# Early gather of two chunks of hi rows during the quantised product phase, with new PSUM bank assignment and a moved SBUF layout

A Trainium2 kernel in raw Bass, reviewed for correctness before it was run.

## The reference

~~~python
import numpy as np
import jax
import jax.numpy as jnp
def _softmax(x, axis=-1):
    return jax.nn.softmax(x, axis=axis)
def _gelu(x):
    return jax.nn.gelu(x, approximate=True)
def _silu(x):
    return jax.nn.silu(x)
def _sigmoid(x):
    return jax.nn.sigmoid(x)
def _layernorm(x, axis=-1, eps=1e-05):
    m = jnp.mean(x, axis=axis, keepdims=True)
    v = jnp.var(x, axis=axis, keepdims=True)
    return (x - m) / jnp.sqrt(v + eps)
def _scatter_add(tgt, idx, src, axis=0):
    return tgt.at[idx].add(src)
def _segment_sum(src, seg, n):
    return jax.ops.segment_sum(src, seg, n)
kernel_name = 'mk_adaln_ffn_d2_seqx_r8_7a10b1'
def setup_inputs(seed: int=0):
    np.random.seed(seed)
    _w = jnp.asarray
    def _rec_inputs():
        import jax
        import jax.numpy as jnp
        _rk = jax.random.key(seed)
        x = -0.0002071 + 1 * jax.random.normal(jax.random.fold_in(_rk, 1), (128, 32, 128), jnp.float32)
        _lenS = 32 - jax.random.randint(jax.random.fold_in(_rk, 7), (128,), 0, max(1, 32 // 4) + 1, jnp.int32)
        _lenS2 = 32 - jax.random.randint(jax.random.fold_in(_rk, 8), (128,), 0, max(1, 32 // 4) + 1, jnp.int32)
        cond_8 = jax.random.uniform(jax.random.fold_in(_rk, 11), (128, 8), jnp.float32, 0.0, 0.983423)
        return (x, cond_8)
    x, cond_8 = _rec_inputs()
    def _L0_cond_setup():
        import jax, jax.numpy as jnp
        import numpy as np
        R = 16
        ALPHA = 32.0
        SCALING = ALPHA / R
        key = jax.random.key(seed)
        ks = jax.random.split(key, 6)
        B, T, C, O, E = (16, 1500, 128, 128, 8)
        x = jax.random.normal(ks[0], (B, T, C), dtype=jnp.float32)
        w = jax.random.uniform(ks[1], (B, E), dtype=jnp.float32)
        W_base = jax.random.normal(ks[2], (O, C), dtype=jnp.float32) * 0.02
        b_base = jax.random.normal(ks[3], (O,), dtype=jnp.float32) * 0.02
        As = jax.random.normal(ks[4], (E, R, C), dtype=jnp.float32) * 0.02
        Bs = jax.random.normal(ks[5], (E, O, R), dtype=jnp.float32) * 0.02
        return {'x': x, 'w': w, 'W_base': W_base, 'b_base': b_base, 'As': As, 'Bs': Bs}
    _L0_cond_all = _L0_cond_setup()
    _L0_cond_in = {k: v for k, v in _L0_cond_all.items() if k in ('W_base', 'b_base', 'As', 'Bs')}
    del _L0_cond_all
    def _L0_ffn_setup():
        import jax, jax.numpy as jnp
        import numpy as np
        EPS = 1e-05
        THRESHOLD = 0.7
        QMAX = 127.0
        def _fake_quant_act(x):
            scale = jnp.maximum(jnp.max(jnp.abs(x)), 1e-08) / QMAX
            q = jnp.round(jnp.clip(x / scale, -QMAX, QMAX)) * scale
            return x + jax.lax.stop_gradient(q - x)
        def _ternary_quant_weight(w):
            absw = jnp.abs(w)
            delta = THRESHOLD * jnp.mean(absw)
            mask = (absw > delta).astype(w.dtype)
            alpha = jnp.sum(absw * mask) / jnp.maximum(jnp.sum(mask), 1.0)
            wq = alpha * jnp.sign(w) * mask
            return w + jax.lax.stop_gradient(wq - w)
        key = jax.random.key(seed)
        k1, k2 = jax.random.split(key)
        B, S, D_IN, D_OUT = (4, 1024, 128, 128)
        x = jax.random.normal(k1, (B, S, D_IN), dtype=jnp.float32)
        weight = jax.random.normal(k2, (D_OUT, D_IN), dtype=jnp.float32) * np.sqrt(2.0 / D_IN)
        gamma = jnp.ones((D_IN,), dtype=jnp.float32)
        beta = jnp.zeros((D_IN,), dtype=jnp.float32)
        return {'x': x, 'weight': weight, 'gamma': gamma, 'beta': beta}
    _L0_ffn_all = _L0_ffn_setup()
    _L0_ffn_in = {k: v for k, v in _L0_ffn_all.items() if k in ('weight', 'gamma', 'beta')}
    del _L0_ffn_all
    def _L1_cond_setup():
        import jax, jax.numpy as jnp
        import numpy as np
        TOP_K = 2
        NUM_MOE_LAYERS = 12
        def _gemma_mlp(x, gate_w, up_w, down_w):
            g = jnp.einsum('bsh,hi->bsi', x, gate_w)
            u = jnp.einsum('bsh,hi->bsi', x, up_w)
            return jnp.einsum('bsi,ih->bsh', jax.nn.gelu(g, approximate=True) * u, down_w)
        key = jax.random.key(seed)
        ks = jax.random.split(key, 8)
        B, S, H, I, E = (32, 32, 128, 512, 8)
        std = 0.02
        return {'x': jax.random.normal(ks[0], (B, S, H), jnp.float32), 'router_logits': jax.random.normal(ks[1], (B, E), jnp.float32), 'skill_gate': jax.random.normal(ks[2], (E, H, I), jnp.float32) * std, 'skill_up': jax.random.normal(ks[3], (E, H, I), jnp.float32) * std, 'skill_down': jax.random.normal(ks[4], (E, I, H), jnp.float32) * std, 'shared_gate': jax.random.normal(ks[5], (H, I), jnp.float32) * std, 'shared_up': jax.random.normal(ks[6], (H, I), jnp.float32) * std, 'shared_down': jax.random.normal(ks[7], (I, H), jnp.float32) * std}
    _L1_cond_all = _L1_cond_setup()
    _L1_cond_in = {k: v for k, v in _L1_cond_all.items() if k in ('skill_gate', 'skill_up', 'skill_down', 'shared_gate', 'shared_up', 'shared_down')}
    del _L1_cond_all
    def _L1_ffn_setup():
        import jax, jax.numpy as jnp
        import numpy as np
        BLOCK = 32
        W_BITS = 4
        ACT_BITS = 16
        def act_qdq(x):
            qmax = 2.0 ** (ACT_BITS - 1) - 1.0
            scale = jnp.maximum(jnp.max(jnp.abs(x)) / qmax, 1e-12)
            return jnp.clip(jnp.round(x / scale), -qmax - 1.0, qmax) * scale
        def fixed_qdq_u16(x):
            scale = 1.0 / 65536.0
            return jnp.clip(jnp.round(x / scale), 0.0, 65535.0) * scale
        def lpbq_dequant(w):
            O, I = w.shape
            qmax = 2.0 ** (W_BITS - 1) - 1.0
            wb = w.reshape(O, I // BLOCK, BLOCK)
            s = jnp.maximum(jnp.max(jnp.abs(wb), axis=-1, keepdims=True) / qmax, 1e-12)
            wq = jnp.clip(jnp.round(wb / s), -qmax - 1.0, qmax) * s
            return wq.reshape(O, I)
        key = jax.random.key(seed)
        k1, k2, k3, k4 = jax.random.split(key, 4)
        B, S, H, I = (2, 512, 128, 384)
        x = jax.random.normal(k1, (B, S, H), jnp.float32)
        w_gate = jax.random.normal(k2, (I, H), jnp.float32) * 0.02
        w_up = jax.random.normal(k3, (I, H), jnp.float32) * 0.02
        w_down = jax.random.normal(k4, (H, I), jnp.float32) * 0.02
        return {'x': x, 'w_gate': w_gate, 'w_up': w_up, 'w_down': w_down}
    _L1_ffn_all = _L1_ffn_setup()
    _L1_ffn_in = {k: v for k, v in _L1_ffn_all.items() if k in ('w_gate', 'w_up', 'w_down')}
    del _L1_ffn_all
    return {'x': x, 'cond_8': cond_8, 'L0_cond_W_base': _L0_cond_in['W_base'], 'L0_cond_b_base': _L0_cond_in['b_base'], 'L0_cond_As': _L0_cond_in['As'], 'L0_cond_Bs': _L0_cond_in['Bs'], 'L0_ffn_weight': _L0_ffn_in['weight'], 'L0_ffn_gamma': _L0_ffn_in['gamma'], 'L0_ffn_beta': _L0_ffn_in['beta'], 'L1_cond_skill_gate': _L1_cond_in['skill_gate'], 'L1_cond_skill_up': _L1_cond_in['skill_up'], 'L1_cond_skill_down': _L1_cond_in['skill_down'], 'L1_cond_shared_gate': _L1_cond_in['shared_gate'], 'L1_cond_shared_up': _L1_cond_in['shared_up'], 'L1_cond_shared_down': _L1_cond_in['shared_down'], 'L1_ffn_w_gate': _L1_ffn_in['w_gate'], 'L1_ffn_w_up': _L1_ffn_in['w_up'], 'L1_ffn_w_down': _L1_ffn_in['w_down']}
def reference(x, cond_8, L0_cond_W_base, L0_cond_b_base, L0_cond_As, L0_cond_Bs, L0_ffn_weight, L0_ffn_gamma, L0_ffn_beta, L1_cond_skill_gate, L1_cond_skill_up, L1_cond_skill_down, L1_cond_shared_gate, L1_cond_shared_up, L1_cond_shared_down, L1_ffn_w_gate, L1_ffn_w_up, L1_ffn_w_down):
    import jax
    import jax.numpy as jnp
    def _L0_cond_ref(x, w, W_base, b_base, As, Bs):
        import jax, jax.numpy as jnp
        import numpy as np
        R = 16
        ALPHA = 32.0
        SCALING = ALPHA / R
        out = jnp.einsum('btc,oc->bto', x, W_base) + b_base
        h = jnp.einsum('btc,erc->bter', x, As)
        lora = jnp.einsum('bter,eor,be->bto', h, Bs, w)
        return out + lora * SCALING
    def _L0_ffn_ref(x, weight, gamma, beta):
        import jax, jax.numpy as jnp
        import numpy as np
        EPS = 1e-05
        THRESHOLD = 0.7
        QMAX = 127.0
        def _fake_quant_act(x):
            scale = jnp.maximum(jnp.max(jnp.abs(x)), 1e-08) / QMAX
            q = jnp.round(jnp.clip(x / scale, -QMAX, QMAX)) * scale
            return x + jax.lax.stop_gradient(q - x)
        def _ternary_quant_weight(w):
            absw = jnp.abs(w)
            delta = THRESHOLD * jnp.mean(absw)
            mask = (absw > delta).astype(w.dtype)
            alpha = jnp.sum(absw * mask) / jnp.maximum(jnp.sum(mask), 1.0)
            wq = alpha * jnp.sign(w) * mask
            return w + jax.lax.stop_gradient(wq - w)
        mu = jnp.mean(x, axis=-1, keepdims=True)
        var = jnp.mean(jnp.square(x - mu), axis=-1, keepdims=True)
        xn = (x - mu) * jax.lax.rsqrt(var + EPS) * gamma + beta
        xq = _fake_quant_act(xn)
        wq = _ternary_quant_weight(weight)
        return jnp.einsum('bsi,oi->bso', xq, wq)
    def _L1_cond_ref(x, router_logits, skill_gate, skill_up, skill_down, shared_gate, shared_up, shared_down):
        import jax, jax.numpy as jnp
        import numpy as np
        TOP_K = 2
        NUM_MOE_LAYERS = 12
        def _gemma_mlp(x, gate_w, up_w, down_w):
            g = jnp.einsum('bsh,hi->bsi', x, gate_w)
            u = jnp.einsum('bsh,hi->bsi', x, up_w)
            return jnp.einsum('bsi,ih->bsh', jax.nn.gelu(g, approximate=True) * u, down_w)
        B = x.shape[0]
        E = skill_gate.shape[0]
        rw = jax.nn.softmax(router_logits.astype(jnp.float32), axis=-1)
        w, sel = jax.lax.top_k(rw, TOP_K)
        w = w / w.sum(axis=-1, keepdims=True)
        w = w.astype(x.dtype)
        scale = 1.0 / NUM_MOE_LAYERS
        w = scale * w + (1.0 - scale) * jax.lax.stop_gradient(w)
        dense_w = jnp.zeros((B, E), x.dtype).at[jnp.arange(B)[:, None], sel].add(w)
        def step(acc, params):
            g, u, d, we = params
            return (acc + we[:, None, None] * _gemma_mlp(x, g, u, d), None)
        out, _ = jax.lax.scan(step, jnp.zeros_like(x), (skill_gate, skill_up, skill_down, dense_w.T))
        out = out + _gemma_mlp(x, shared_gate, shared_up, shared_down)
        return out
    def _L1_ffn_ref(x, w_gate, w_up, w_down):
        import jax, jax.numpy as jnp
        import numpy as np
        BLOCK = 32
        W_BITS = 4
        ACT_BITS = 16
        def act_qdq(x):
            qmax = 2.0 ** (ACT_BITS - 1) - 1.0
            scale = jnp.maximum(jnp.max(jnp.abs(x)) / qmax, 1e-12)
            return jnp.clip(jnp.round(x / scale), -qmax - 1.0, qmax) * scale
        def fixed_qdq_u16(x):
            scale = 1.0 / 65536.0
            return jnp.clip(jnp.round(x / scale), 0.0, 65535.0) * scale
        def lpbq_dequant(w):
            O, I = w.shape
            qmax = 2.0 ** (W_BITS - 1) - 1.0
            wb = w.reshape(O, I // BLOCK, BLOCK)
            s = jnp.maximum(jnp.max(jnp.abs(wb), axis=-1, keepdims=True) / qmax, 1e-12)
            wq = jnp.clip(jnp.round(wb / s), -qmax - 1.0, qmax) * s
            return wq.reshape(O, I)
        x = act_qdq(x)
        up = act_qdq(x @ lpbq_dequant(w_up).T)
        gate = act_qdq(x @ lpbq_dequant(w_gate).T)
        sig = fixed_qdq_u16(jax.nn.sigmoid(gate))
        gate = act_qdq(gate * sig)
        o = act_qdq(gate * up)
        return o @ lpbq_dequant(w_down).T
    x = x + _L0_ffn_ref(_L0_cond_ref(x, cond_8, L0_cond_W_base, L0_cond_b_base, L0_cond_As, L0_cond_Bs), L0_ffn_weight, L0_ffn_gamma, L0_ffn_beta)
    x = x + _L1_ffn_ref(_L1_cond_ref(x, cond_8, L1_cond_skill_gate, L1_cond_skill_up, L1_cond_skill_down, L1_cond_shared_gate, L1_cond_shared_up, L1_cond_shared_down), L1_ffn_w_gate, L1_ffn_w_up, L1_ffn_w_down)
    return x
_drawn_inputs = setup_inputs
def setup_inputs(seed=0):
    import zlib
    import numpy as np
    out = dict(_drawn_inputs(seed))
    spreads = {'L0_ffn_gamma': (1.0, 0.2), 'L0_ffn_beta': (0.0, 0.1)}
    factors = {}
    for name, (base, spread) in spreads.items():
        noise = np.random.default_rng([zlib.crc32(name.encode()), seed]).standard_normal(out[name].shape)
        drawn = base * np.exp(spread * noise) if base else spread * noise
        out[name] = jnp.asarray(drawn.astype(out[name].dtype))
    for name, factor in factors.items():
        out[name] = (out[name] * factor).astype(out[name].dtype)
    return out
~~~

## The kernel before

This version passed the check below.

Parts that the change does not touch are left out, as marked.

~~~python
from contextlib import ExitStack
import concourse.bass as bass
from concourse import mybir
F32 = mybir.dt.float32
F32R = mybir.dt.float32r
BF16 = mybir.dt.bfloat16
I32 = mybir.dt.int32
I16 = mybir.dt.int16
U16 = mybir.dt.uint16
U32 = mybir.dt.uint32
ALU = mybir.AluOpType
ACT = mybir.ActivationFunctionType
X = mybir.AxisListType.X
ADD, SUB, MUL = ALU.add, ALU.subtract, ALU.mult
RADD = bass.bass_isa.ReduceOp.add
RMAX = bass.bass_isa.ReduceOp.max
T = 32
E = 8
NT = 70
NSLOT = 288
CH = 18
RM = 12582912.0
EARLY = 3
class Queue:
    def __init__(self, sem):
        self.sem, self.n, self.items = sem, 0, []
    def do(self, fn, *waits, sig=True):
        self.n += bool(sig)
        self.items.append((waits, fn, self.sem if sig else None, 1))
        return (self.sem, self.n)
    def dma(self, fn, sem, count, *waits):
        self.items.append((waits, fn, sem, 16))
        return (sem, 16 * count)
    def wait(self, *waits):
        self.items.append((waits, None, None, 0))
    def emit(self, eng):
        seen = {}
        for waits, fn, sem, by in self.items:
            for s, v in waits:
                if v > seen.get(s.name, 0):
                    eng.wait_ge(s, v)
                    seen[s.name] = v
            if fn is not None:
                ins = fn(eng)
                if sem is not None:
                    ins.then_inc(sem, by)
def program(nc, x, cond, Wb, bb, As, Bs, fw, gamma, beta, sg, su, sd, hg, hu, hd, wg, wu, wd, out):
    ctx = ExitStack()
    with ctx:
        base = 16512
        off = [base]
        def at(name, shape, dt, o=None):
            n = 2 if dt in (BF16, I16, U16) else 4
            for d in shape[1:]:
                n *= d
# ... lines 56 to 59 left out
            assert o + n <= 229344, (name, o + n)
            return nc.alloc_sbuf_tensor_at(name, shape, dt, offset=o)
        def sem(name):
            return ctx.enter_context(nc.semaphore(name))
        ps = ctx.enter_context(nc.psum_tensor("ps", [128, 4096], F32))
        bank = [ps[:, 512 * i:512 * i + 512] for i in range(8)]
        X1h = at("X1h", [128, T, 128], F32R)
        X1l = at("X1l", [128, T, 128], F32R)
        identF = at("identF", [128, 128], F32)
        identR = at("identR", [128, 128], F32R)
        WQ = at("WQ", [128, 9, 128], F32)
        Pm = at("Pm", [128, NSLOT], F32R)
        S = at("S", [128, 192], F32)
        S4 = at("S4", [128, 48], F32)
# ... lines 74 to 76 left out
        WMh = [at(f"WMh{m}", [128, E * 512], F32R) for m in range(2)]
        WMl = [at(f"WMl{m}", [128, E * 512], F32R) for m in range(2)]
        WD = at("WD", [128, 2, E * 512], F32R)
        RB = off[0]
        xin = at("xin", [128, T, 128], F32)
        xnT = at("xnT", [128, T * 128], F32)
        xTh = at("xTh", [128, 3, 512], F32R)
        xTl = at("xTl", [128, 3, 512], F32R)
        hs = at("hs", [128, 512], F32)
        hTh = at("hTh", [128, 2, 512], F32R)
        hTl = at("hTl", [128, 2, 512], F32R)
        xn = at("xn", [128, 2, 512], F32)
        zs = at("zs", [128, 512], F32)
        stg = at("stg", [128, 4, 512], F32)
        WbTh = at("WbTh", [128, 128], F32R)
        WbTl = at("WbTl", [128, 128], F32R)
        AsTh = at("AsTh", [128, 128], F32R)
        AsTl = at("AsTl", [128, 128], F32R)
        BTh = at("BTh", [128, 128], F32R)
        BTl = at("BTl", [128, 128], F32R)
        w2T = at("w2T", [128, 128], F32)
        tern = at("tern", [128, 128], BF16)
        qT = at("qT", [128, T * 128], BF16, RB + 32768)
        o = RB + 16384
        wbr = at("wbr", [128, 128], F32, o)
        asr = at("asr", [128, 128], F32, o + 512)
        bsr = at("bsr", [128, 128], F32, o + 1024)
        w2r = at("w2r", [128, 128], F32, o + 1536)
        o += 8192
        fwr = at("fwr", [128, 128], F32, o)
        tneg = at("tneg", [128, 128], F32, o + 512)
        tpos = at("tpos", [128, 128], F32, o + 1024)
        tsc = at("tsc", [128, 128], F32, o + 1536)
        ones = at("ones", [128, 128], F32, o + 2048)
        tri = at("tri", [128, 128], F32, o + 2560)
        iof = at("iof", [128, NSLOT], F32, o + 3072)
        tmpP = at("tmpP", [128, NSLOT], F32, o + 4224)
        ioi = at("ioi", [128, NSLOT], I32, o + 5376)
        etF = at("etF", [1, 72], F32, o + 6528)
        ST = at("ST", [128, 2, 52], F32, o + 7168)
        o = RB
        XW = CH * 128
        xg = [[at("xgh0", [128, XW], F32R, o + 40960), at("xgh1", [128, XW], F32R, o)],
              [at("xgl0", [128, XW], F32R, o + 50176), at("xgl1", [128, XW], F32R, o + 9216)]]
        Hb = at("Hb", [128, 2, 512], F32, o + 18432)
        HTh = at("HTh", [128, 2, 512], F32R, o + 22528)
        HTl = at("HTl", [128, 2, 512], F32R, o + 26624)
        Gb = at("Gb", [128, 2, 512], F32, o + 30720)
        Yb = at("Yb", [128, 4, 128], F32, o + 34816)
        stgB = at("stgB", [128, 2, 512], F32, o + 36864)
        SHh = [at(f"SHh{m}", [128, 512], F32R, o + 59392 + 2048 * m) for m in range(2)]
        SHl = [at(f"SHl{m}", [128, 512], F32R, o + 63488 + 2048 * m) for m in range(2)]
        SD = at("SD", [128, 2, 512], F32R, o + 67584)
        C = at("C", [128, T, 128], F32, R1)
        G0 = at("G0", [128, T, 128], F32, R1 + 16384)
        G1 = at("G1", [128, T, 128], F32, R1 + 32768)
        HSh = at("HSh", [128, 2, 4, 512], F32R, R1 + 49152)
        HSl = at("HSl", [128, 2, 4, 512], F32R, R1 + 65536)
        HbS = at("HbS", [128, 4, 512], F32, R1 + 81920)
        XCh = at("XCh", [128, 4096], F32R, R1 + 16384)
        XCl = at("XCl", [128, 4096], F32R, R1 + 32768)
        U = at("U", [128, 3, 4096], F32, R1 + 49152)
        G = at("G", [128, 3, 4096], F32, RB)
        WFh = at("WFh", [128, 6, 128], F32R, RB + 49152)
        WFl = at("WFl", [128, 6, 128], F32R, RB + 52224)
        WFd = at("WFd", [128, 3, 2, 128], F32R, RB + 55296)
        ob = at("ob", [128, 4, 512], F32, RB + 58368)
        tS = at("tS", [128, 4, 1024], F32, R1)
        C_i = at("C_i", [128, 4096], I16, RB + 40960)
        U_i = at("U_i", [128, 3 * 4096], I16, R1 + 49152)
        G_i = at("G_i", [128, 3 * 4096], I16, R1 + 16384)
        t_i = at("t_i", [128, 4, 1024], U16, R1 + 40960)
        UF = at("UF", [128, 6, 1024], F32, R1 + 73728)
        O_i = at("O_i", [128, 3, 4096], I16, R1 + 49152)
        Oh = at("Oh", [128, 3, 4096], F32R, RB)
        Ol = at("Ol", [128, 3, 4096], F32R, R1)
        yscr = nc.dram_tensor("yscr", (4 * NT, 4096), F32, kind="Internal").ap()
        pe, act, dve, pool, sp = (Queue(sem(n)) for n in ("s_pe", "s_act", "s_dve", "s_pool", "s_sp"))
        def tr(o_, i_, id_):
            return lambda e: e.transpose(o_, i_, id_)
        def mm(o_, l, r, start, stop):
            return lambda e: e.matmul(o_, l, r, start=start, stop=stop, skip_group_check=True)
        def cp(o_, i_):
            return lambda e: e.tensor_copy(o_, i_)
        def acp(o_, i_, func=ACT.Copy, **kw):
            return lambda e: e.activation(o_, i_, func, **kw)
        def tt(o_, a, b, op):
            return lambda e: e.tensor_tensor(o_, a, b, op)
        def ts(o_, a, s1, s2, op0, op1=ALU.bypass):
            return lambda e: e.tensor_scalar(o_, a, s1, s2, op0, op1)
        def stt(o_, a, s, b, op0, op1):
            return lambda e: e.scalar_tensor_tensor(out=o_, in0=a, scalar=s, in1=b, op0=op0, op1=op1)
        def red(o_, i_, op, absv=False):
            return lambda e: e.tensor_reduce(o_, i_, X, op, apply_absolute_value=absv)
        def split(src, hi, lo, *waits, free=()):
            a = act.do(acp(hi, src), *waits, *free)
            return a, dve.do(tt(lo, src, hi.bitcast(F32), SUB), a, *waits, *free)
        s_in = [sem(f"s_in{i}") for i in range(8)]
        s_stg = [sem(f"s_stg{i}") for i in range(4)]
        l_x, l_stg, stg_free = [], {}, {}
        def load_w(n):
            e_, m, b = n // 3, n % 3, n % 4
            src = (sg, su, sd)[m][e_]
            dst = stg[:, b, :]
            if m == 2:
                src, dst = src.rearrange("(c p) h -> p c h", p=128), dst.rearrange("p (c h) -> p c h", c=4)
            l_stg[n] = sp.dma(lambda e: e.dma_start(dst, src), s_stg[b], n // 4 + 1, *opt(stg_free, n - 4))
        def opt(d, k):
            return (d[k],) if k in d else ()
        l_cond = act.dma(lambda e: e.dma_start(S[:, 0:8], cond), s_in[0], 1)
        act.dma(lambda e: e.dma_start(asr[:, :], As.rearrange("e r c -> (e r) c")), s_in[1], 1)
        act.dma(lambda e: e.dma_start(bsr[:, :].rearrange("o (e r) -> o e r", e=E), Bs.rearrange("e o r -> o e r")), s_in[1], 2)
        l_w0 = act.dma(lambda e: e.dma_start(wbr[:, :], Wb), s_in[1], 3)
        def load_x(j):
            k = sem(f"s_x{j}")
            l_x.append(sp.dma(lambda e, j=j: e.dma_start(xin[:, 8 * j:8 * j + 8, :], x[:, 8 * j:8 * j + 8, :]), k, 1))
        load_x(0)
        load_w(0)
# ... lines 195 to 213 left out
        def split_w(count):
            nonlocal nw
            for n in range(nw, min(nw + count, 3 * E)):
                e_, m, b = n // 3, n % 3, n % 4
                ws = slice(512 * e_, 512 * e_ + 512)
                hi, lo = ((WMh[m][:, ws], WMl[m][:, ws]) if m < 2 else (WD[:, 0, ws], WD[:, 1, ws]))
                if n % 3 == 2 and n > 4:
                    a = pool.do(ts(hi, stg[:, b, :], 1.0, 0.0, MUL, ADD), l_stg[n])
                else:
                    a = act.do(acp(hi, stg[:, b, :]), l_stg[n])
                stg_free[n] = pool.do(tt(lo, stg[:, b, :], hi.bitcast(F32), SUB), a)
# ... lines 225 to 228 left out
        def route():
            b = dve.do(lambda e: e.tensor_reduce(S[:, 12:13], S[:, 0:8], X, ALU.max, negate=True), l_cond)
            c_e = act.do(acp(S[:, 16:24], S[:, 0:8], ACT.Exp, bias=S[:, 12:13], scale=1.0, accum_out=S[:, 13:14]), b)
            a = dve.do(ts(w2r[:, :].rearrange("b (e r) -> b e r", e=E),
                          S[:, 0:8].rearrange("b (e a) -> b e a", a=1).broadcast_to([128, E, 16]), 2.0, None, MUL), l_cond)
            p_ = pe.do(tr(bank[6][:, 384:512], w2r[:, :], identF[:, :]), a, k_id)
            tok["w2"] = dve.do(cp(w2T[:, :], bank[6][:, 384:512]), p_)
            d_ = dve.do(lambda e: e.reciprocal(S[:, 14:15], S[:, 13:14]), c_e)
            dve.do(cp(identR[:, :], identF[:, :]), k_id)
            tok["idR"] = (dve.sem, dve.n)
            d_ = dve.do(ts(S[:, 16:24], S[:, 16:24], S[:, 14:15], None, MUL), d_)
            a = dve.do(cp(iof[:, :], ioi[:, :]), k_io8)
            d_ = dve.do(lambda e: e.max(S[:, 24:32], S[:, 16:24]), d_)
            yield
            d_i = dve.do(lambda e: e.max_index(sidx[:, :], S[:, 24:32], S[:, 16:24]), d_)
            d_ = dve.do(tt(S[:, 32:33], S[:, 24:25], S[:, 25:26], ADD), d_)
            dve.do(cp(S[:, 40:42], sidx[:, 0:2]), d_i)
            d_ = dve.do(lambda e: e.reciprocal(S[:, 33:34], S[:, 32:33]), d_)
            d2 = (dve.sem, dve.n - 1)
            dve.do(ts(S[:, 48:56], iof[:, 0:8], S[:, 40:41], None, ALU.is_equal), d2)
            d_ = dve.do(ts(S[:, 34:36], S[:, 24:26], S[:, 33:34], None, MUL), d_)
            d3 = dve.do(ts(S[:, 56:64], iof[:, 0:8], S[:, 41:42], None, ALU.is_equal), d2)
            d_ = dve.do(ts(S[:, 36:38], S[:, 34:36], 1.0 - 1.0 / 12, None, MUL), d_)
            d4 = dve.do(tt(S[:, 64:72], S[:, 48:56], S[:, 56:64], ADD), d3)
            tok["w01"] = dve.do(stt(S[:, 38:40], S[:, 34:36], 1.0 / 12, S[:, 36:38], MUL, ADD), d_)
            pe.do(mm(bank[6][:, 0:8], tri[:, :], S[:, 64:72], True, True), d4, k_tri, sig=False)
            p_ = pe.do(mm(bank[6][:, 8:16], ones[:, :], S[:, 64:72], True, True))
            yield
            dve.do(cp(S[:, 72:80], bank[6][:, 0:8]), p_)
            d_ = dve.do(ts(S[:, 80:88], bank[6][:, 8:16], 0.25, 0.375, MUL, ADD), p_)
            yield
            d_ = dve.do(ts(S[:, 80:88], S[:, 80:88], RM, RM, ADD, SUB), d_)
            yield
            d_ = dve.do(cp(S[:, 88:96], S[:, 80:88]), d_)
            yield
            for i in range(1, E):
# ... lines 265 to 268 left out
            yield
            d_ = dve.do(stt(S[:, 96:104], S[:, 96:104], 4.0, S[:, 72:80], MUL, ADD), d_)
            for i in range(1, E - 1):
                yield
                d5 = dve.do(stt(etF[:, :], iof[0:1, 0:72], S[0:1, 88 + i:89 + i], etF[:, :], ALU.is_ge, ADD), d5)
                if i < 3:
                    k = 48 if i == 1 else 56
                    d_ = dve.do(tt(S[:, k:k + 8], S[:, k:k + 8], S[:, 96:104], MUL), d_)
                if i == 3:
# ... lines 278 to 307 left out
            p_ = pe.do(tr(bank[6][:, 128:256], tpos[:, :], identF[:, :]))
            d_ = dve.do(ts(S[:, 140:141], bank[6][:, 18:19], 1.0, None, ALU.max), p_)
            tok["tern"] = dve.do(cp(tern[:, :], bank[6][:, 128:256]), p_)
            yield
            d_ = dve.do(lambda e: e.reciprocal(S[:, 141:142], S[:, 140:141]), d_)
            yield
            tok["alpha"] = dve.do(tt(S[:, 142:143], S[:, 141:142], bank[6][:, 19:20], MUL), d_)
        routing = route()
        def fill(k=1):
# ... lines 317 to 320 left out
        RMC, NRM = S4[:, 36:37], S4[:, 37:38]
        fill(1)
        split_w(1)
        pe.do(tr(bank[7][:, 0:128], wbr[:, :], identF[:, :]), l_w0, k_id, sig=False)
        pe.do(tr(bank[7][:, 128:256], asr[:, :], identF[:, :]), sig=False)
        p_ = pe.do(tr(bank[7][:, 256:384], bsr[:, :], identF[:, :]))
        d_ws, a_ws = None, {}
        small = ((WbTh, WbTl), (AsTh, AsTl), (BTh, BTl))
        for i, (h_, l_) in enumerate(small):
            a_ws[i] = act.do(acp(h_[:, :], bank[7][:, 128 * i:128 * i + 128]), p_)
        fill(1)
        for i, (h_, l_) in enumerate(small):
            d_ws = dve.do(tt(l_[:, :], bank[7][:, 128 * i:128 * i + 128], h_[:, :].bitcast(F32), SUB), a_ws[2])
        A0, A1, AZ, A2, A3 = (bank[0], bank[1]), bank[2], bank[3], (bank[4], bank[7]), bank[5]
        a_xh, d_xl, d_hs, a_hh, k_hl, p_h, p_z = {}, {}, {}, {}, {}, {}, {}
        a_zs, p_n, d_st, a_xn, p_s, a_x3, d_red = {}, {}, {}, {}, {}, {}, {}
        def root(v, a):
# ... lines 338 to 346 left out
            yield
            tok["st"] = dve.do(stt(v[:, 48:52], v[:, 24:28], -0.5, v[:, 44:48], MUL, MUL), d_)
        none = iter(())
        for n in range(13):
            if n < 8:
                for t in range(4):
                    p_ = pe.do(tr(A0[n % 2][:, 128 * t:128 * t + 128], xin[:, 4 * n + t, :], identF[:, :]),
                               l_x[n // 2], k_id, *opt(d_xl, n - 2), sig=(t == 3))
                a_xh[n] = act.do(acp(xTh[:, n % 3, :], A0[n % 2]), p_, *opt(p_z, n - 3))
            rt = none
            if 0 <= n - 4 < 8:
# ... lines 358 to 361 left out
            if 0 <= j < 8:
                pe.do(mm(A1, AsTh[:, :], xTh[:, j % 3, :], True, False), a_xh[j], d_ws, a_ws[1], *opt(d_hs, j - 1), sig=False)
                pe.do(mm(A1, AsTl[:, :], xTh[:, j % 3, :], False, False), sig=False)
                p_h[j] = pe.do(mm(A1, AsTh[:, :], xTl[:, j % 3, :], False, True), d_xl[j])
            j = n - 3
            if 0 <= j < 8:
                a_zs[j] = act.do(acp(zs[:, :], AZ, ACT.Identity, bias=S[:, 143:144]), p_z[j], l_fw, *opt(p_n, j - 1))
                Z = A2[j % 2]
                for t in range(4):
                    p_n[j] = pe.do(tr(Z[:, 128 * t:128 * t + 128], zs[:, 128 * t:128 * t + 128], identF[:, :]),
                                   a_zs[j], *opt(a_xn, j - 2), sig=(t == 3))
            next(rt, None)
            j = n - 1
            if 0 <= j < 8:
                d_hs[j] = dve.do(tt(hs[:, :].rearrange("p (t b) -> p t b", t=4), A1.rearrange("p (t b) -> p t b", t=4),
                                    w2T[:, :].rearrange("p (a b) -> p a b", a=1).broadcast_to([128, 4, 128]), MUL),
                                 p_h[j], tok["w2"], *opt(k_hl, j - 1))
                a_hh[j] = act.do(acp(hTh[:, j % 2, :], hs[:, :]), d_hs[j], *opt(p_z, j - 2))
                k_hl[j] = pool.do(tt(hTl[:, j % 2, :], hs[:, :], hTh[:, j % 2, :].bitcast(F32), SUB), a_hh[j])
            if n < 8:
                d_xl[n] = dve.do(tt(xTl[:, n % 3, :], A0[n % 2], xTh[:, n % 3, :].bitcast(F32), SUB), a_xh[n], *opt(p_z, n - 3))
            split_w((0, 0, 1, 1, 1, 1, 1, 1, 1, 1, 2, 2, 0)[n])
            next(rt, None)
            j = n - 3
            if 0 <= j < 8:
                Z, v = A2[j % 2], ST[:, j % 2, :]
                w = v[:, 0:24].rearrange("p (t k) -> p k t", k=6)
                for t in range(4):
                    dve.do(lambda e, t=t, v=v, Z=Z: e.bn_stats(v[:, 6 * t:6 * t + 6], Z[:, 128 * t:128 * t + 128]),
                           p_n[j], *opt(a_xn, j - 2))
                    last = (dve.sem, dve.n)
                    next(rt, None)
                fill(1)
# ... lines 395 to 401 left out
            if 0 <= j < 8:
                for t in range(4):
                    p_s[j] = pe.do(tr(A3[:, 128 * t:128 * t + 128], xn[:, j % 2, 128 * t:128 * t + 128], identF[:, :]),
                                   a_xn[j], *opt(a_x3, j - 1), sig=(t == 3))
                late = (tok["P"], tok["et"], tok["alpha"]) if j >= 4 else ()
                a_x3[j] = act.do(acp(xnT[:, 512 * j:512 * j + 512], A3, ACT.Identity, scale=S[:, 8:9], bias=S[:, 9:10]),
                                 p_s[j], l_fw, *late, d_ws)
            j = n - 2
            if 0 <= j < 8:
                b = j % 3
                pe.do(mm(AZ, WbTh[:, :], xTh[:, b, :], True, False), *opt(a_zs, j - 1), sig=False)
                pe.do(mm(AZ, WbTl[:, :], xTh[:, b, :], False, False), sig=False)
                pe.do(mm(AZ, WbTh[:, :], xTl[:, b, :], False, False), sig=False)
                pe.do(mm(AZ, BTh[:, :], hTh[:, j % 2, :], False, False), a_hh[j], sig=False)
                pe.do(mm(AZ, BTl[:, :], hTh[:, j % 2, :], False, False), sig=False)
                p_z[j] = pe.do(mm(AZ, BTh[:, :], hTl[:, j % 2, :], False, True), k_hl[j])
            j = n - 5
            if 0 <= j - 1 < 8:
                d_red[j - 1] = dve.do(red(S[:, 183 + j:184 + j], xnT[:, 512 * j - 512:512 * j], ALU.max, True), a_x3[j - 1])
            fill(2)
            j = n - 3
            if 0 <= j < 8:
                d0 = dve.do(stt(v[:, 36:40], v[:, 32:36], 1.0 / 32, v[:, 28:32], MUL, ADD), d0, d1)
            fill(1)
            if 0 <= j < 8:
                d_st[j] = dve.do(ts(v[:, 40:44], v[:, 36:40], 0.25, 1e-5, MUL, ADD), d0)
            fill(2)
            j = n - 4
            if 0 <= j < 8:
                Z, v = A2[j % 2], ST[:, j % 2, :]
                for t in range(4):
                    a_xn[j] = act.do(acp(xn[:, j % 2, 128 * t:128 * t + 128], Z[:, 128 * t:128 * t + 128], ACT.Identity,
                                         scale=v[:, 44 + t:45 + t], bias=v[:, 48 + t:49 + t]), tok["st"], *opt(p_s, j - 2))
            split_w((1, 1, 1, 1, 1, 1, 1, 1, 1, 1, 1, 0, 0)[n])
            if n == 4:
                sp.dma(lambda e: e.dma_start(WQ[:, 0:3, :], wu.rearrange("(k p) h -> p k h", p=128)), s_in[3], 1)
                sp.dma(lambda e: e.dma_start(WQ[:, 3:6, :], wg.rearrange("(k p) h -> p k h", p=128)), s_in[3], 2)
                l_r9 = sp.dma(lambda e: e.dma_start(WQ[:, 6:9, :], wd.rearrange("p (k i) -> p k i", k=3)), s_in[3], 3)
        fill(100)
        d_red[7] = dve.do(red(S[:, 191:192], xnT[:, 3584:4096], ALU.max, True), a_x3[7])
        act.do(acp(S[:, 11:12], S[:, 13:14], ACT.Gelu_apprx_tanh))
        k_wm = (pool.sem, pool.n)
        a_wm = (act.sem, act.n)
        d_w01, d_sidx, d_P, d_et, d_idR = tok["w01"], tok["sidx"], tok["P"], tok["et"], tok["idR"]
        d_ = dve.do(red(S[:, 180:181], S[:, 184:192], ALU.max), d_red[7])
        def allmax(src, dst, d_):
            return pool.do(lambda e: e.partition_all_reduce(dst, src, 128, RMAX), d_)
        k_ = allmax(S[:, 180:181], S[:, 181:182], d_)
        d_ = dve.do(ts(S[:, 182:183], S[:, 181:182], 1e-8, 1.0 / 127, ALU.max, MUL), k_)
        dve.do(lambda e: e.reciprocal(S[:, 183:184], S[:, 182:183]), d_)
        d_sa = dve.do(tt(S[:, 180:181], S[:, 182:183], S[:, 142:143], MUL), d_)
        a_q, p_q, d_q, x_h, x_l, d_qt = {}, {}, {}, {}, {}, {}
        lastA = (pe.sem, pe.n), (act.sem, act.n)
        bx = 0
        fbx = {4: (), 5: (), 6: (), 7: ()}
        got = {("m", 0): []}
        def quant(j):
            c = slice(512 * j, 512 * j + 512)
            a_q[j] = act.do(acp(xnT[:, c], xnT[:, c], ACT.Identity, scale=S[:, 183:184], bias=RMC), d_sa, d_rm)
            d_qt[j] = dve.do(ts(qT[:, c], xnT[:, c], RM, None, SUB), a_q[j], *lastA)
        def product(j):
            c = slice(512 * j, 512 * j + 512)
            for t in range(4):
                p_ = pe.do(mm(bank[j % 4][:, 128 * t:128 * t + 128], qT[:, c][:, 128 * t:128 * t + 128], tern[:, :],
                              True, True), d_qt[j], *opt(d_q, j - 4), sig=(t == 3))
            p_q[j] = p_
        def add_x(j):
            xj = xin[:, 4 * j:4 * j + 4, :].rearrange("p t c -> p (t c)")
            xh = X1h[:, 4 * j:4 * j + 4, :].rearrange("p t c -> p (t c)")
            xl = X1l[:, 4 * j:4 * j + 4, :].rearrange("p t c -> p (t c)")
            d_q[j] = dve.do(stt(xj, bank[j % 4], S[:, 180:181], xj, MUL, ADD), p_q[j])
            x_h[j] = act.do(acp(xh, xj), d_q[j])
            x_l[j] = pool.do(tt(xl, xj, xh.bitcast(F32), SUB), x_h[j])
        def early(j, part):
            nonlocal bx
            k = 4 + bx % 4
            bx += 1
            src = (X1h, X1l)[part]
            for t in range(4):
                p_ = pe.do(mm(bank[k][:, 72 * t:72 * t + 72], src[:, 4 * j + t, :], Pm[:, 0:72], True, True),
                           (x_h, x_l)[part][j], *fbx[k], *lastA, d_P, sig=(t == 3))
            o_ = xg[part][0][:, :].rearrange("p (s t) -> p t s", t=T)[:, 4 * j:4 * j + 4, :]
            i_ = bank[k][:, 0:288].rearrange("p (t s) -> p t s", s=72)
            d_ = dve.do(cp(o_, i_), p_, *lastA) if part else act.do(acp(o_, i_), p_, *lastA)
            fbx[k] = (d_,)
            got[("m", 0)].append(d_)
        reg = {}
        def expert_of(i):
            def ld(e):
                reg[i] = e.value_load(etI[0:1, i:i + 1], min_val=0, max_val=7 * 512)
            pe.items.append(((d_et,), ld, None, 0))
        expert_of(0)
        for j in range(13):
            if j < 8:
                quant(j)
            if 1 <= j < 9:
                product(j - 1)
            if 2 <= j < 10:
                add_x(j - 2)
            if 3 <= j < 11:
                early(j - 3, 0)
            if 5 <= j:
                early(j - 5, 1)
        part1 = [(pool.sem, pool.n), (dve.sem, dve.n), (act.sem, act.n), (pe.sem, pe.n)]
        s_sh = [sem(f"s_sh{k}") for k in range(2)]
        k_s = {}
        for m in range(3):
            dst, src = stgB[:, m % 2, :], (hg, hu, hd)[m]
            if m == 2:
                dst, src = dst.rearrange("p (c h) -> p c h", c=4), src.rearrange("(c p) h -> p c h", p=128)
            l = sp.dma(lambda e, dst=dst, src=src: e.dma_start(dst, src), s_sh[m % 2], m // 2 + 1, *part1, *opt(k_s, m - 2))
            hi, lo = (SHh[m][:, :], SHl[m][:, :]) if m < 2 else (SD[:, 0, :], SD[:, 1, :])
            a = pool.do(ts(hi, stgB[:, m % 2, :], 1.0, 0.0, MUL, ADD), l, *part1)
            k_s[m] = pool.do(tt(lo, stgB[:, m % 2, :], hi.bitcast(F32), SUB), a)
        k_sh = k_s[2]
        def four_bits():
            Sb = S4[:, 0:36]
            w9 = WQ[:, :, :].rearrange("p k (q i) -> p (k q) i", i=32)
            def wide(c):
                return c.rearrange("p (q a) -> p q a", a=1).broadcast_to([128, 36, 32])
            d_ = dve.do(lambda e: e.tensor_reduce(Sb, w9, X, ALU.max, apply_absolute_value=True), l_r9)
            yield
            d_ = dve.do(ts(Sb, Sb, 1.0 / 7.0, 1e-12, MUL, ALU.max), d_)
            yield
            d_ = dve.do(lambda e: e.reciprocal(S[:, 104:140], Sb), d_)
            yield
            d_ = dve.do(tt(w9, w9, wide(S[:, 104:140]), MUL), d_)
            yield
            d_ = dve.do(ts(WQ[:, :, :], WQ[:, :, :], RM, RM, ADD, SUB), d_)
            yield
            tok["wq"] = dve.do(tt(w9, w9, wide(Sb), MUL), d_)
        BG, BU, BT, BY, BX = (bank[0], bank[1]), (bank[2], bank[3]), (bank[4], bank[5]), bank[6], bank[7]
        fG, fU, fT, fY, fX = [(), ()], [(), ()], [(), ()], (), ()
        fxg = [(), ()]
        bits = four_bits()
        fH, fHT, fYb = [(), ()], [(), ()], [(), (), (), ()]
        first = tuple(part1)
        units = {("m", c): [(p, t0, min(7, T - t0)) for t0 in range(0, T, 7) for p in range(2)] for c in range(1, 4)}
        units.update({("s", j): [(0, 4 * j, 4), (1, 4 * j, 4)] for j in range(8)})
        def gather(key):
            nonlocal fX
            kind, c = key
            part, t0, nt = units[key].pop(0)
            src = (X1h, X1l)[part]
            half = c % 2 if kind == "m" else c // 4
            dst = xg[part][half]
            w = 4 * CH if kind == "m" else 128
            for t in range(nt):
                rhs = Pm[:, w * c:w * c + w] if kind == "m" else identR[:, :]
                p_ = pe.do(mm(BX[:, w * t:w * t + w], src[:, t0 + t, :], rhs, True, True), *first, *fX, d_P, d_idR,
                           sig=(t == nt - 1))
            if kind == "m":
                o_ = dst.rearrange("p (s t) -> p t s", t=T)[:, t0:t0 + nt, :]
            else:
                o_ = dst[:, 512 * (c % 4):512 * (c % 4) + 512].rearrange("p (t s) -> p t s", s=128)
            a = act.do(acp(o_, BX[:, 0:w * nt].rearrange("p (t s) -> p t s", s=w)), p_, *first, *fxg[half])
            fX = (a,)
            got.setdefault(key, []).append(a)
        d_h, s_ht = {}, {}
        def gu(i):
            b = i % 2
            c, k = i // CH, i % CH
            xh, xl = (xg[p][c % 2][:, 128 * k:128 * k + 128] for p in range(2))
            pe.wait(*got[("m", c)], k_wm, a_wm, d_et, *fG[b], *fU[b], *first)
            if i:
                expert_of(i)
            for m, B in ((0, BG[b]), (1, BU[b])):
                pe.do(lambda e, B=B, m=m: e.matmul(B, xh, WMh[m][:, bass.ds(reg[i], 512)], start=True, stop=False), sig=False)
                pe.do(lambda e, B=B, m=m: e.matmul(B, xh, WMl[m][:, bass.ds(reg[i], 512)], start=False, stop=False), sig=False)
                p_ = pe.do(lambda e, B=B, m=m: e.matmul(B, xl, WMh[m][:, bass.ds(reg[i], 512)], start=False, stop=True))
                if m == 0:
                    a = act.do(acp(Gb[:, b, :], B, ACT.Gelu_apprx_tanh), p_, *opt(d_h, i - 2), *first)
                    fG[b] = (a,)
            d_h[i] = dve.do(tt(Hb[:, b, :], Gb[:, b, :], BU[b], MUL), p_, a, *fH[b])
            fU[b] = (d_h[i],)
            if i + 1 == NT or k == CH - 1:
                fxg[c % 2] = (p_,)
        def turn(i):
            b = i % 2
            for q in range(4):
# ... lines 582 to 586 left out
            fT[b] = (s_ht[i],)
        s_y = [sem(f"s_y{k}") for k in range(4)]
        y_tok = [None] * 4
        def down(i):
            nonlocal fY
            b = i % 2
            out_ = BY[:, 0:256].rearrange("p (a n) -> p a n", a=2)
# ... lines 594 to 609 left out
        def shared_up(n):
            j, q, b = n // 4, n % 4, n % 2
            xs = slice(512 * (j % 4), 512 * (j % 4) + 512)
            xh, xl = (xg[p][j // 4][:, xs] for p in range(2))
            ws = slice(128 * q, 128 * q + 128)
            for m, B in ((0, BG[b]), (1, BU[b])):
                pe.do(mm(B, SHh[m][:, ws], xh, True, False), *got[("s", j)], k_sh, *(fG[b], fU[b])[m], sig=False)
                pe.do(mm(B, SHl[m][:, ws], xh, False, False), sig=False)
                p_up[n] = pe.do(mm(B, SHh[m][:, ws], xl, False, True))
                if m == 0:
                    a_up[n] = act.do(acp(Gb[:, b, :], B, ACT.Gelu_apprx_tanh), p_up[n], *opt(d_hb, n - 2),
                                     *opt(d_h, NT - 1), *opt(d_h, NT - 2))
                    fG[b] = (a_up[n],)
        for i in range(NT + 2):
# ... lines 624 to 634 left out
            if nxt[1] < 4:
                if units[nxt]:
                    gather(nxt)
            elif i < NT:
                for j in range(4):
                    if units[("s", j)]:
                        gather(("s", j))
                        break
        moe_done = ((pe.sem, pe.n), (dve.sem, dve.n), (act.sem, act.n))
        s_g = sem("s_g")
        pool.wait(*y_tok, d_sidx, *moe_done)
        l_g = None
# ... lines 647 to 653 left out
        def shared_hidden(n):
            d_hb[n] = dve.do(tt(HbS[:, n % 4, :], Gb[:, n % 2, :], BU[n % 2], MUL), p_up[n], a_up[n], *opt(h_lo, n - 4), *moe_done)
            fU[n % 2] = (d_hb[n],)
        def shared_split(n):
            j, q = n // 4, n % 4
            a = act.do(acp(HSh[:, j % 2, q, :], HbS[:, n % 4, :]), d_hb[n], *fHS[j % 2], *moe_done)
            h_lo[n] = (dve if n < 5 or n > 29 else pool).do(tt(HSl[:, j % 2, q, :], HbS[:, n % 4, :], HSh[:, j % 2, q, :].bitcast(F32), SUB), a)
        def flat(A, j, a=0, b=4):
            return A[:, 4 * j + a:4 * j + b, :].rearrange("p t c -> p (t c)")
        def weigh(j):
            k_g[j] = pool.do(ts(flat(G0, j), flat(G0, j), S[:, 38:39], 0.0, MUL, ADD), l_g, d_w01)
            d_k[j] = dve.do(stt(flat(G0, j), flat(G1, j), S[:, 39:40], flat(G0, j), MUL, ADD), k_g[j])
        def shared_down(m):
            j, q = m // 4, m % 4
            B, ws = (BY, BT[0])[j % 2], slice(128 * (m % 4), 128 * (m % 4) + 128)
            hi, lo = HSh[:, j % 2, q, :], HSl[:, j % 2, q, :]
            pe.do(mm(B, SD[:, 0, ws], hi, q == 0, False), h_lo[m], *fYS[j % 2], sig=False)
            pe.do(mm(B, SD[:, 1, ws], hi, False, False), sig=False)
            p_ = pe.do(mm(B, SD[:, 0, ws], lo, False, q == 3), sig=(q == 3))
            if q == 3:
                fHS[j % 2] = (p_,)
                if j < EARLY:
                    d_y[j] = act.do(acp(flat(C, j), B), p_)
                else:
                    d_y[j] = dve.do(tt(flat(C, j), B, flat(C, j), ADD), p_, a_k[j])
                fYS[j % 2] = (d_y[j],)
        def turn_k(j):
            nonlocal fK
            for t in range(4):
                p_ = pe.do(tr(BT[1][:, 128 * t:128 * t + 128], G0[:, 4 * j + t, :], identF[:, :]), d_k[j], *fK, sig=(t == 3))
# ... lines 684 to 753 left out
        def up_gate(w_, j):
# ... lines 755 to 757 left out
            for q in range(3):
                k = bi % 8
                B = bank[k]
# ... lines 761 to 790 left out
        NP = len(edge) - 1
        def pc(p):
            return slice(edge[p], edge[p + 1])
        def part(A, k, p):
            return A[:, k, 0:edge[p + 1] - edge[p]]
        ON_POOL = (2, 4, 6, 8, 10)
        PIECES = (0, 1, 3, 2, 5, 4, 7, 6, 9, 8, 11, 10, 12, 13)
        THEN = {0: (0,), 1: (1,), 3: (3,), 5: (5, 2), 7: (7, 4), 9: (9, 6), 11: (11, 8), 12: (12,), 13: (10, 13)}
# ... lines 799 to 910 left out
_INS = ['x', 'cond_8', 'L0_cond_W_base', 'L0_cond_b_base', 'L0_cond_As', 'L0_cond_Bs', 'L0_ffn_weight', 'L0_ffn_gamma',
        'L0_ffn_beta', 'L1_cond_skill_gate', 'L1_cond_skill_up', 'L1_cond_skill_down', 'L1_cond_shared_gate',
        'L1_cond_shared_up', 'L1_cond_shared_down', 'L1_ffn_w_gate', 'L1_ffn_w_up', 'L1_ffn_w_down']
def kernel(**inputs):
# ... lines 915 to 920 left out
    for name in _INS:
        a = _np.ascontiguousarray(inputs[name])
        arrays[f"in_{name}_dram"] = a
        args.append(nc.dram_tensor(f"in_{name}_dram", a.shape, _mybir.dt.from_np(a.dtype), kind="ExternalInput").ap())
    args.append(nc.dram_tensor("out_0_dram", (128, 32, 128), _mybir.dt.float32, kind="ExternalOutput").ap())
# ... lines 926 to 929 left out
~~~

## The change

While the first layer's product and residual are still streaming, the kernel already gathers the hi part of expert chunks 0 and 1 with one 144-column one-hot matmul per token position; before, it gathered only chunk 0. Two Scalar copies per step then evacuate a pair of PSUM banks into `xgh0` and `xgh1`. To make this possible, `xgh1` moves out of the live `xin` area into the dead `zs`/`stg` area, and the shared-expert weights `SHh`/`SHl` take its old place. The product phase shrinks to two PSUM banks, and the main expert loop gathers only the lo part of chunk 1.

~~~diff
--- before.py
+++ after.py
@@ -115,19 +115,19 @@
         etF = at("etF", [1, 72], F32, o + 6528)
         ST = at("ST", [128, 2, 52], F32, o + 7168)
         o = RB
         XW = CH * 128
-        xg = [[at("xgh0", [128, XW], F32R, o + 40960), at("xgh1", [128, XW], F32R, o)],
+        xg = [[at("xgh0", [128, XW], F32R, o + 40960), at("xgh1", [128, XW], F32R, o + 59392)],
               [at("xgl0", [128, XW], F32R, o + 50176), at("xgl1", [128, XW], F32R, o + 9216)]]
         Hb = at("Hb", [128, 2, 512], F32, o + 18432)
         HTh = at("HTh", [128, 2, 512], F32R, o + 22528)
         HTl = at("HTl", [128, 2, 512], F32R, o + 26624)
         Gb = at("Gb", [128, 2, 512], F32, o + 30720)
         Yb = at("Yb", [128, 4, 128], F32, o + 34816)
         stgB = at("stgB", [128, 2, 512], F32, o + 36864)
-        SHh = [at(f"SHh{m}", [128, 512], F32R, o + 59392 + 2048 * m) for m in range(2)]
-        SHl = [at(f"SHl{m}", [128, 512], F32R, o + 63488 + 2048 * m) for m in range(2)]
-        SD = at("SD", [128, 2, 512], F32R, o + 67584)
+        SHh = [at(f"SHh{m}", [128, 512], F32R, o + 2048 * m) for m in range(2)]
+        SHl = [at(f"SHl{m}", [128, 512], F32R, o + 4096 + 2048 * m) for m in range(2)]
+        SD = at("SD", [128, 2, 512], F32R, o + 68608)
         C = at("C", [128, T, 128], F32, R1)
         G0 = at("G0", [128, T, 128], F32, R1 + 16384)
         G1 = at("G1", [128, T, 128], F32, R1 + 32768)
         HSh = at("HSh", [128, 2, 4, 512], F32R, R1 + 49152)
@@ -450,42 +450,49 @@
         d_ = dve.do(ts(S[:, 182:183], S[:, 181:182], 1e-8, 1.0 / 127, ALU.max, MUL), k_)
         dve.do(lambda e: e.reciprocal(S[:, 183:184], S[:, 182:183]), d_)
         d_sa = dve.do(tt(S[:, 180:181], S[:, 182:183], S[:, 142:143], MUL), d_)
         a_q, p_q, d_q, x_h, x_l, d_qt = {}, {}, {}, {}, {}, {}
-        lastA = (pe.sem, pe.n), (act.sem, act.n)
-        bx = 0
-        fbx = {4: (), 5: (), 6: (), 7: ()}
-        got = {("m", 0): []}
+        lastA = (pe.sem, pe.n), (act.sem, act.n), k_wm
+        fbx = {}
+        got = {("m", 0): [], ("m", 1): []}
         def quant(j):
             c = slice(512 * j, 512 * j + 512)
             a_q[j] = act.do(acp(xnT[:, c], xnT[:, c], ACT.Identity, scale=S[:, 183:184], bias=RMC), d_sa, d_rm)
             d_qt[j] = dve.do(ts(qT[:, c], xnT[:, c], RM, None, SUB), a_q[j], *lastA)
         def product(j):
             c = slice(512 * j, 512 * j + 512)
             for t in range(4):
-                p_ = pe.do(mm(bank[j % 4][:, 128 * t:128 * t + 128], qT[:, c][:, 128 * t:128 * t + 128], tern[:, :],
-                              True, True), d_qt[j], *opt(d_q, j - 4), sig=(t == 3))
+                p_ = pe.do(mm(bank[j % 2][:, 128 * t:128 * t + 128], qT[:, c][:, 128 * t:128 * t + 128], tern[:, :],
+                              True, True), d_qt[j], *opt(d_q, j - 2), sig=(t == 3))
             p_q[j] = p_
         def add_x(j):
             xj = xin[:, 4 * j:4 * j + 4, :].rearrange("p t c -> p (t c)")
             xh = X1h[:, 4 * j:4 * j + 4, :].rearrange("p t c -> p (t c)")
             xl = X1l[:, 4 * j:4 * j + 4, :].rearrange("p t c -> p (t c)")
-            d_q[j] = dve.do(stt(xj, bank[j % 4], S[:, 180:181], xj, MUL, ADD), p_q[j])
+            d_q[j] = dve.do(stt(xj, bank[j % 2], S[:, 180:181], xj, MUL, ADD), p_q[j])
             x_h[j] = act.do(acp(xh, xj), d_q[j])
             x_l[j] = pool.do(tt(xl, xj, xh.bitcast(F32), SUB), x_h[j])
         def early(j, part):
-            nonlocal bx
-            k = 4 + bx % 4
-            bx += 1
+            k = 2 + j % 2 if part else 4 + 2 * (j % 2)
+            w = 72 if part else 144
             src = (X1h, X1l)[part]
             for t in range(4):
-                p_ = pe.do(mm(bank[k][:, 72 * t:72 * t + 72], src[:, 4 * j + t, :], Pm[:, 0:72], True, True),
-                           (x_h, x_l)[part][j], *fbx[k], *lastA, d_P, sig=(t == 3))
-            o_ = xg[part][0][:, :].rearrange("p (s t) -> p t s", t=T)[:, 4 * j:4 * j + 4, :]
-            i_ = bank[k][:, 0:288].rearrange("p (t s) -> p t s", s=72)
-            d_ = dve.do(cp(o_, i_), p_, *lastA) if part else act.do(acp(o_, i_), p_, *lastA)
+                o_ = ps[:, 512 * k + w * t:512 * k + w * t + w] if part else \
+                    ps[:, 512 * (k + t // 2) + w * (t % 2):512 * (k + t // 2) + w * (t % 2) + w]
+                p_ = pe.do(mm(o_, src[:, 4 * j + t, :], Pm[:, 0:w], True, True),
+                           (x_h, x_l)[part][j], *fbx.get(k, ()), *lastA, d_P, sig=(t == 3))
+            def rows(c):
+                return xg[part][c][:, :].rearrange("p (s t) -> p t s", t=T)[:, 4 * j:4 * j + 4, :]
+            if part:
+                d_ = dve.do(cp(rows(0), bank[k][:, 0:288].rearrange("p (t s) -> p t s", s=72)), p_, *lastA)
+                got["m", 0].append(d_)
+            else:
+                B = ps[:, 512 * k:512 * k + 1024].rearrange("p (b x) -> p b x", b=2)[:, :, 0:288].rearrange(
+                    "p b (t s) -> p b t s", s=144)
+                for c in range(2):
+                    d_ = act.do(acp(rows(c).rearrange("p (b t) s -> p b t s", b=2), B[:, :, :, 72 * c:72 * c + 72]), p_, *lastA)
+                    got["m", c].append(d_)
             fbx[k] = (d_,)
-            got[("m", 0)].append(d_)
         reg = {}
         def expert_of(i):
             def ld(e):
                 reg[i] = e.value_load(etI[0:1, i:i + 1], min_val=0, max_val=7 * 512)
@@ -535,9 +542,9 @@
         fxg = [(), ()]
         bits = four_bits()
         fH, fHT, fYb = [(), ()], [(), ()], [(), (), (), ()]
         first = tuple(part1)
-        units = {("m", c): [(p, t0, min(7, T - t0)) for t0 in range(0, T, 7) for p in range(2)] for c in range(1, 4)}
+        units = {("m", c): [(p, t0, min(7, T - t0)) for t0 in range(0, T, 7) for p in range(2) if c > 1 or p] for c in range(1, 4)}
         units.update({("s", j): [(0, 4 * j, 4), (1, 4 * j, 4)] for j in range(8)})
         def gather(key):
             nonlocal fX
             kind, c = key
~~~

## The check

The check is the build for the chip, then a run in the instruction-level simulator with its race detector on. The run must end, and the outputs must be finite and agree with the reference within bounds. The ways it can end:

A. it passes
B. a data race: two accesses to the same memory (SBUF, PSUM or DRAM) that nothing orders, a PSUM bank conflict among them
C. a semaphore race: a wait that different increments can meet, or an increment or clear that is not ordered with a wait and can change what the wait sees
D. deadlock or hang: instructions wait on each other for ever, whether the build finds the cycle, the simulator stops, or the run times out
E. NaN or inf turns up in an output or on the way
F. wrong values: finite, but they differ from the reference by more than the check allows
G. a read of memory that was never written or still holds another tile's data, or an access out of bounds
H. the build refuses the kernel: no space, an operand or instruction that the hardware rules do not allow, or a check of the builder such as low-precision accumulation
I. the chip stops the program with an error

## The review, before the run

**SBUF layout.** Offsets from `RB`:
- `xin` 0–16384, `xnT` –32768, `qT` 32768–40960.
- `zs` 59392–61440, `stg` 61440–69632, the small weights 69632–72704, `w2T` –73216, `tern` –73472.
- New `xgh1` is 59392–68608, new `SD` 68608–72704, new `SHh`/`SHl` 0–8192.

`xgh1` and `SD` abut exactly. `SD` ends below `w2T` and `tern`, so the allocation limit is not newly approached.

**`xgh1` over `zs` and `stg`.** This place deserves the least trust, because the write now happens before `part1`.
- `zs` is written by Scalar and read by the PE transposes. `lastA` carries both counts.
- `stg` is also read by Pool (`stg_free[n] = pool.do(...)`, and some `hi` copies). The old `lastA` had no Pool term; the new one adds `k_wm`.
- The `split_w` calls sum to 1 + 12 + 11 = 24 = `3 * E`, so `k_wm`, taken after the loop, covers every split. The DMA writes to `stg` precede those splits through `l_stg`.
- Both Scalar copies in `early` wait `*lastA`.

**`SHh`/`SHl` over `xin`.** Pool writes them with `l, *part1`, and `part1` holds the Pool, Vector, Scalar and PE counts after the loop. `xin` is dead by then. `xgl1` at 9216 begins above 8192.

**`SD` over `BTh`/`BTl` and the tail of `stg`.** It is written after `part1`, so this is safe.

**Late phase.** `G` and `Oh` now cover the SH weights instead of `xgh1`, and `ob` covers `xgh1` instead of the SH weights. Both operands are read by the same `shared_up` matmuls, through n = 31. An order that protected one protects the other. The writers of `ob` are not shown, but `ob` already overlapped the SH weights.

**PSUM banks in the loop.**
- `product` uses banks 0–1 and waits `d_q[j-2]`. `add_x(j-2)` is emitted one iteration earlier, so the token exists.
- Lo gathers use bank `2 + j % 2`, freed by the Vector copy two steps back through `fbx`.
- Hi gathers use pairs 4–5 and 6–7. `fbx[k]` holds the second Scalar copy, which follows the first in order.
- The three sets are disjoint.
- Earlier readers of banks 2–7 were Scalar and Vector. `lastA` covers Scalar. Vector is covered because PE has already waited `d_qt` and `x_h`/`x_l`, which follow `d_q`.

**Shapes.**
- Each hi matmul writes 144 columns at 0 or 144 of one bank, so none crosses a bank.
- Source view `[128, 2, 2, 72]` has strides 512, 144, 1. Destination `rows(c)`, split as `(b t)`, has strides 2, 1, 32. The order t = 2b + t' matches on both sides.
- A Scalar read over two banks is legal; the Trainium skill's "Advanced Engine Details and Errata" says one instruction may read several PSUM banks.
- All 288 columns read per bank are written. Each matmul is a lone group, so the second start loses no data.

**Tokens.**
- `got["m", 1]` gets eight Scalar tokens here. The five remaining units (`if c > 1 or p`) append theirs in the first expert iterations, well before `gu(18)` waits on the list.
- Chunks 2 and 3 keep ten units each.
- `fxg` is unchanged. Chunk 3 overwrites half 1 only after `gu(35)`.
- All 288 columns of `Pm` are final, since routing is drained by `fill(100)`.

**Deadlock.** In iteration j, PE runs product(j−1), hi(j−3), lo(j−5). Each waits on Scalar, Vector or Pool work that does not wait on later PE work. Scalar's copies for hi(j−3) come after `x_h[j-2]`, which needs only product(j−2). No cycle exists.

**Numerics.** The gather stays a one-hot selection of the same hi values, so no result should change.

**Residual doubt.** Hidden lines could use a moved region or a removed name such as `bx`. Nothing visible suggests it.

Chances: A 89%, B 5%, C 1%, D 1%, E 0.5%, F 1.5%, G 0.5%, H 1%, I 0.5%.

Forecast: A

## The result

The version passed the check.

## Which parts matter

Each of these was run through the same check:

- the change without its part at lines 119 to 119 (from `xg = [[at("xgh0", [128, XW], F32R, o + 40960), at("xgh1", [128, XW], F`) of the kernel before: failed with a data race ("RaceCondition: Single-core race (core 0) / WRITE(xgh1_99) without proper synchronization with prior op READ(xin_64) which is Pool instruction #54, but this WRITE is only synchronized with Pool instructions through #52. / Prior Instruction I-456 :  PL TensorTensor wait:S[s_act]>=98 out=[dt.float32r@X1l_50_set:[[4096, 128], [1, 512]]] in=[dt.float32@xin_64_set:[[4096, 128], [1, 512]], dt.float32@X1h_49_set:[[4096, 128], [1, 512]]] op=AluOpType.subtract  update:S[s_pool]++1")
- the change without its part at lines 127 to 129 (from `SHh = [at(f"SHh{m}", [128, 512], F32R, o + 59392 + 2048 * m) for m in `) of the kernel before: read memory that it had not written, or went out of bounds ("RuntimeError: Attempt to read data for sbuf tensor xgh1_99 (id: 56) accessed memory that's potentially conflicting with /   - SHh0_108 (line 61, ")

## Why

The version passed, and two runs with a part left out show that the SBUF moves are needed.

**`xgh1` leaves `xin`.** `early(j, 0)` now writes `xgh1` inside the product loop, while `add_x` still uses `xin`. The hi matmuls wait for `x_h[j]` and the copies for `p_, *lastA`. Neither waits for the Pool subtraction `x_l[j]`, which reads `xin`.

At the old offset `o`, `xgh1` covers bytes 0–9216 from `RB`, which is 18 of the 32 token slabs of `xin`. The run with that offset kept failed with exactly this race: the write of `xgh1_99` against a Pool read of `xin_64`, with Pool ordered only "through #52" and the reader being #54. By count, the first hi copy is emitted in trip 3, when `add_x` has reached only slab group 1. Parts of groups 2 to 4 would also have been overwritten before use (not run).

**The shared weights leave 59392.** They are written after `*part1`, so after the early copies into `xgh1`. With the old offsets, `SHh`, `SHl` and `SD` fill 59392–71680 and lie over the new `xgh1` (59392–68608). The run with those offsets kept failed on a read of `xgh1_99` that conflicts with `SHh0`. In the visible code the first reader of that half is `gu(18)`, since `c = i // CH`. The new places are 0–8192, dead `xin`, with `xgl1` starting at 9216, and 68608–72704, from the end of `xgh1` to the start of `w2T`.

**`xgh1` over `zs` and `stg`.** Scalar and PE users are covered by the counts in `lastA`. Pool reads `stg` in the splits, and `lastA` now carries `k_wm`, taken after all 24 splits. A second path exists: `quant` waits for `d_sa`, which follows `k_`, a later Pool increment, so Scalar has passed the splits by then anyway. No run left `k_wm` out, so its necessity is not settled.

**PSUM.** Product uses banks 0–1, lo gathers 2–3, hi gathers pairs 4–5 and 6–7. `product(m)` is emitted in trip m+1 and waits for `d_q[m-2]`, emitted in trip m. Had the wait stayed at `j - 4` with two banks, a matmul could have overwritten a sum that Vector had not read (not run). Hi and lo keys in `fbx` never meet. For a hi pair `fbx[k]` keeps only the second Scalar copy; its semaphore value also counts the first.

**Values.** Columns 72–143 of `Pm` are what `gather` takes for chunk 1 (`w * c` with w = 72). The view `[:, :, :, 72 * c:72 * c + 72]` and the split `(b t)` run over token positions in the same order. The five remaining chunk 1 units carry the lo part. Exchanging the bank and token dimensions would misplace rows (not run).

The late-phase writers of `ob` and `G` are partly left out. Their ordering is supported by the pass, not by a line shown.

## On a chip

The race detector, which looks for PSUM bank conflicts too, reported none, but the pass is not a run on a chip; by the Trainium skill's "PSUM — Partial Sum Buffer", two engines in one bank and quadrant at once raise an error and can damage data, and the semaphore waits and disjoint bank sets in the code are what prevent it. Nothing shown measures the change on a chip, its speed included.

## The review in hindsight

The forecast of A was right. The deciding step was computing every offset from `RB` and asking, for each moved buffer, who last used the bytes and which token covers that use. It singled out `xgh1`, "because the write now happens before `part1`", and both part-left-out runs failed on accesses to `xgh1`.

Two things are thin. The review credits the Pool ordering over `stg` to `k_wm` alone, although `d_sa` follows the later Pool operation `k_` and already gives Scalar that order. It also never works out in its body what the old offset would have done: the hi copies wait for `x_h` but not for `x_l`, which is the race that the first run reports.

## What to carry to other kernels

When a write is moved earlier, past a barrier that used to protect it, list every buffer that shares its bytes and find the last reader and the last writer on each engine and DMA queue; a wait on one consumer of a value does not by itself cover a second consumer on another engine. When buffers trade places, check each new occupant against the others' full lifetimes, because moving only one of them failed here in two different ways. When the number of PSUM banks in a rotation shrinks, the reuse distance in the wait has to shrink with it unless another wait already orders the reuse, since otherwise a matmul can overwrite a result that its reader has not yet taken.
